# A change to a kernel

A Trainium2 kernel in raw Bass. Each change is traced through the code before it is run; then its result is given, and at the end why.

## The kernel

This version passes the check below.

~~~python
import concourse.bass as bass
from concourse import mybir
from concourse.alu_op_type import AluOpType
from contextlib import ExitStack
fp32 = mybir.dt.float32
i32 = mybir.dt.int32
ACT = mybir.ActivationFunctionType
BATCH, D, FIELDS = 512, 128, 26
NV = FIELDS + 1
TB = 128
TILES = BATCH // TB
N1, N2 = 512, 256
C1, C2 = N1 // 128, N2 // 128
QUADS, Q = 4, 32
SLOTS = NV - 1
ZC = -(-SLOTS // QUADS)
GRP = 4
GROUPS = -(-NV // GRP)
VPAD = 32
def members(g):
    return range(g * GRP, min((g + 1) * GRP, NV))
def pair_row(i):
    return D + i * (NV - 1) - i * (i - 1) // 2
def chunk_rows(c):
    return Q * min(QUADS, SLOTS - QUADS * c)
def dlrm_tower(nc, dense, ids, tables, w1, b1, w2, b2, w3, out):
    with ExitStack() as ctx:
        def sb(name, shape, dt=fp32):
            return ctx.enter_context(nc.sbuf_tensor(name, shape, dt))
        def pb(name, shape):
            return ctx.enter_context(nc.psum_tensor(name, shape, fp32))
        def sem(name):
            return ctx.enter_context(nc.semaphore(name))
        idx = sb("idx", [TB, TILES, FIELDS], i32)
        rows = sb("rows", [TB, NV, D])
        vecT = sb("vecT", [D, TB, VPAD])
        pairs = sb("pairs", [128, ZC, TB])
        ident = sb("ident", [128, 128])
        w1d = sb("w1d", [D, N1])
        w1e = sb("w1e", [D, N1])
        w1z = sb("w1z", [128, ZC, N1])
        w2s = sb("w2s", [128, C1, N2])
        w3s = sb("w3s", [128, C2])
        b1s = sb("b1s", [128, C1])
        b2s = sb("b2s", [128, C2])
        h1 = sb("h1", [128, C1, TB])
        h2 = sb("h2", [128, C2, TB])
        y = sb("y", [1, BATCH])
        turned = [pb(f"turned{k}", [128, GRP, TB]) for k in range(2)]
        gram = pb("gram", [128, TB // QUADS, Q])
        h1p = pb("h1p", [128, C1, TB])
        h2p = pb("h2p", [128, C2, TB])
        yp = pb("yp", [1, TB])
        ids_in = sem("ids_in")
        dense_in = sem("dense_in")
        w1z_in = sem("w1z_in")
        w1d_in = sem("w1d_in")
        small_in = sem("small_in")
        gathered = [sem(f"gathered{g}") for g in range(GROUPS)]
        ident_zero = sem("ident_zero")
        ident_ready = sem("ident_ready")
        w1z_zero = sem("w1z_zero")
        pairs_zero = sem("pairs_zero")
        w1d_ready = sem("w1d_ready")
        turn_done = sem("turn_done")
        vec_dve = sem("vec_dve")
        vec_act = sem("vec_act")
        gram_done = sem("gram_done")
        pairs_dve = sem("pairs_dve")
        pairs_act = sem("pairs_act")
        h1_done = sem("h1_done")
        h1_ready = sem("h1_ready")
        h2_done = sem("h2_done")
        h2_ready = sem("h2_ready")
        y_done = sem("y_done")
        y_ready = sem("y_ready")
        stored = sem("stored")
        block = ctx.enter_context(nc.Block())
        EVEN = len(range(0, GROUPS, 2))
        ODD = GROUPS - EVEN
        @block.sync
        def _(sp):
            sp.dma_start(idx[:, :, :], ids.rearrange("(t p) f -> p t f", p=TB)).then_inc(ids_in, 16)
            sp.dma_start(rows[:, 0, :], dense[0:TB, :]).then_inc(dense_in, 16)
            sp.dma_start(w1d[:, :], w1[0:D, :]).then_inc(w1d_in, 16)
            sp.dma_start(w1e[:, :], w1[w1.shape[0] - D:, :]).then_inc(w1d_in, 16)
            sp.wait_ge(w1z_zero, 1)
            for i in range(SLOTS):
                p = Q * (i % QUADS)
                n = NV - 1 - i
                sp.dma_start(w1z[p + i + 1:p + NV, i // QUADS, :],
                             w1[pair_row(i):pair_row(i) + n, :]).then_inc(w1z_in, 16)
            sp.dma_start(w2s[:, :, :], w2.rearrange("(c p) n -> p c n", p=128)).then_inc(small_in, 16)
            sp.dma_start(w3s[:, :], w3).then_inc(small_in, 16)
            sp.dma_start(b1s[:, :], b1).then_inc(small_in, 16)
            sp.dma_start(b2s[:, :], b2).then_inc(small_in, 16)
            with sp.Fori(1, TILES) as t:
                sp.wait_ge(turn_done, t * GROUPS - (GROUPS - 1))
                sp.dma_start(rows[:, 0, :], dense[bass.ds(t * TB, TB), :]).then_inc(dense_in, 16)
            sp.wait_ge(y_ready, TILES)
            sp.dma_start(out, y[:, :]).then_inc(stored, 16)
            sp.wait_ge(stored, 16)
        @block.gpsimd
        def _(pool):
            nc.gpsimd.memset(ident[:, :], 0.0).then_inc(ident_zero, 1)
            pool.wait_ge(ident_zero, 1)
            nc.gpsimd.affine_select(out=ident[:, :], in_=ident[:, :], compare_op=AluOpType.not_equal, fill=1.0,
                                    base=0, pattern=[[-1, 128]], channel_multiplier=1).then_inc(ident_ready, 1)
            pool.wait_ge(ids_in, 16)
            for t in range(TILES):
                for g in range(GROUPS):
                    if t > 0:
                        pool.wait_ge(turn_done, (t - 1) * GROUPS + g + 1)
                    for v in members(g):
                        if v == 0:
                            continue
                        pool.indirect_dma_start(rows[:, v, :], None, tables[v - 1][:, :],
                                                bass.IndirectOffsetOnAxis(ap=idx[:, t, v - 1:v], axis=0)
                                                ).then_inc(gathered[g], 16)
        @block.tensor
        def _(pe):
            def wait_bank(t, g, peeled):
                done, k = (vec_dve, EVEN) if g % 2 == 0 else (vec_act, ODD)
                n = t * k + g // 2
                if not (peeled and g < 2):
                    pe.wait_ge(done, n)
            def turn_tile(t, peeled=False):
                for g in range(GROUPS):
                    n = len([v for v in members(g) if v > 0])
                    pe.wait_ge(gathered[g], t * (16 * n) + 16 * n)
                    if g == 0:
                        pe.wait_ge(dense_in, t * 16 + 16)
                    wait_bank(t, g, peeled)
                    for v in members(g):
                        last = nc.tensor.transpose(turned[g % 2][:, v - g * GRP, :], rows[:, v, :], ident[:, :])
                    last.then_inc(turn_done, 1)
            def gram_tile(t, peeled=False):
                pe.wait_ge(vec_dve, t * EVEN + EVEN)
                pe.wait_ge(vec_act, t * ODD + ODD)
                for k in range(TB // QUADS):
                    for q in range(QUADS):
                        v = vecT[:, q * Q + k, :]
                        last = nc.tensor.matmul(gram[q * Q:q * Q + NV, k, 0:SLOTS], v[:, 0:NV], v[:, 0:SLOTS],
                                                start=True, stop=True)
                last.then_inc(gram_done, 1)
            def mlp_tile(t, peeled=False):
                for n in range(C1):
                    ns = slice(n * 128, (n + 1) * 128)
                    if n == 0 and peeled:
                        pe.wait_ge(w1d_ready, 1)
                    nc.tensor.matmul(h1p[:, n, :], w1d[:, ns], vecT[:, :, 0], start=True, stop=False)
                    if n == 0:
                        pe.wait_ge(pairs_dve, t + 1)
                        pe.wait_ge(pairs_act, t + 1)
                        if peeled:
                            pe.wait_ge(w1z_in, 16 * SLOTS)
                    for c in range(ZC):
                        k = chunk_rows(c)
                        last = nc.tensor.matmul(h1p[:, n, :], w1z[0:k, c, ns], pairs[0:k, c, :],
                                                start=False, stop=(c == ZC - 1))
                last.then_inc(h1_done, 1)
            def mlp2_tile(t, peeled=False):
                pe.wait_ge(h1_ready, t + 1)
                for m in range(C2):
                    for n in range(C1):
                        last = nc.tensor.matmul(h2p[:, m, :], w2s[:, n, m * 128:(m + 1) * 128], h1[:, n, :],
                                                start=(n == 0), stop=(n == C1 - 1))
                last.then_inc(h2_done, 1)
                pe.wait_ge(h2_ready, t + 1)
                for m in range(C2):
                    last = nc.tensor.matmul(yp[:, :], w3s[:, m:m + 1], h2[:, m, :],
                                            start=(m == 0), stop=(m == C2 - 1))
                last.then_inc(y_done, 1)
            pe.wait_ge(ident_ready, 1)
            turn_tile(0, True)
            gram_tile(0)
            mlp_tile(0, True)
            pe.wait_ge(small_in, 64)
            mlp2_tile(0)
            with pe.Fori(1, TILES) as t:
                turn_tile(t)
                gram_tile(t)
                mlp_tile(t)
                mlp2_tile(t)
        def pairs_copy(copy, s):
            for jm in range(QUADS):
                n = len(range(jm, SLOTS, QUADS))
                last = copy(pairs[jm * Q:jm * Q + NV, 0:n, s * Q:(s + 1) * Q],
                            gram[s * Q:s * Q + NV, :, jm:jm + (n - 1) * QUADS + 1:QUADS].rearrange("p k c -> p c k"))
            return last
        def vec_copy(copy, g):
            n = len(members(g))
            return copy(vecT[:, :, g * GRP:g * GRP + n].rearrange("p b v -> p v b"), turned[g % 2][:, 0:n, :])
        @block.vector
        def _(dve):
            nc.vector.memset(w1z[:, :, :], 0.0).then_inc(w1z_zero, 1)
            nc.vector.memset(pairs[:, :, :], 0.0).then_inc(pairs_zero, 1)
            dve.wait_ge(w1d_in, 32)
            nc.vector.tensor_tensor(w1d[:, :], w1d[:, :], w1e[:, :], AluOpType.add).then_inc(w1d_ready, 1)
            dve.wait_ge(pairs_zero, 1)
            def tile(t, peeled=False):
                for g in range(0, GROUPS, 2):
                    dve.wait_ge(turn_done, t * GROUPS + g + 1)
                    vec_copy(nc.vector.tensor_copy, g).then_inc(vec_dve, 1)
                dve.wait_ge(gram_done, t + 1)
                pairs_copy(nc.vector.tensor_copy, 0)
                pairs_copy(nc.vector.tensor_copy, 1).then_inc(pairs_dve, 1)
                dve.wait_ge(h2_done, t + 1)
                for m in range(C2):
                    last = nc.vector.tensor_scalar(h2[:, m, :], h2p[:, m, :], b2s[:, m:m + 1], 0.0,
                                                   AluOpType.add, AluOpType.max)
                last.then_inc(h2_ready, 1)
                dve.wait_ge(y_done, t + 1)
                nc.vector.tensor_copy(y[:, bass.ds(t * TB, TB)], yp[:, :]).then_inc(y_ready, 1)
            tile(0)
            with dve.Fori(1, TILES) as t:
                tile(t)
        @block.scalar
        def _(act):
            act.wait_ge(pairs_zero, 1)
            def tile(t, peeled=False):
                for g in range(1, GROUPS, 2):
                    act.wait_ge(turn_done, t * GROUPS + g + 1)
                    vec_copy(nc.scalar.copy, g).then_inc(vec_act, 1)
                act.wait_ge(gram_done, t + 1)
                pairs_copy(nc.scalar.copy, 2)
                pairs_copy(nc.scalar.copy, 3).then_inc(pairs_act, 1)
                act.wait_ge(h1_done, t + 1)
                for n in range(C1):
                    last = nc.scalar.activation(h1[:, n, :], h1p[:, n, :], ACT.Relu, bias=b1s[:, n:n + 1])
                last.then_inc(h1_ready, 1)
            act.wait_ge(small_in, 64)
            tile(0)
            with act.Fori(1, TILES) as t:
                tile(t)
INPUTS = (["r_dense_features", "ids"] + [f"tbl_{f}" for f in range(FIELDS)]
          + ["W_top1", "b_top1", "W_top2", "b_top2", "W_top3"])
def kernel(**inputs):
    import numpy as np
    import concourse.bacc as bacc
    from concourse import mybir
    from concourse.bass_utils import run_bass_kernel_spmd as run
    nc = bacc.Bacc("TRN2", target_bir_lowering=False, num_devices=1)
    arrays, ap = {}, {}
    for name in INPUTS:
        a = np.asarray(inputs[name])
        if name in ("b_top1", "b_top2", "W_top3"):
            a = a.reshape(-1, 128).T
        a = np.ascontiguousarray(a)
        arrays["in_" + name] = a
        ap[name] = nc.dram_tensor("in_" + name, a.shape, mybir.dt.from_np(a.dtype), kind="ExternalInput").ap()
    out = nc.dram_tensor("out_y", (1, BATCH), mybir.dt.float32, kind="ExternalOutput").ap()
    dlrm_tower(nc, ap["r_dense_features"], ap["ids"], [ap[f"tbl_{f}"] for f in range(FIELDS)],
               ap["W_top1"], ap["b_top1"], ap["W_top2"], ap["b_top2"], ap["W_top3"], out)
    r = run(nc, [arrays], core_ids=[0])
    return r.results[0]["out_y"].reshape(BATCH, 1)
~~~

## The check

Each version is built for the chip and then run in the instruction-level simulator with its race detector on. The run must end, and the outputs must be finite and agree with the reference within bounds. A version can fail by a data race, a semaphore race, a deadlock, NaN or inf, wrong values, a read of memory that it has not written, or a refusal by the build. The simulator fills memory that was never written with NaN and refuses most reads of bytes that still belong to an earlier tile. The race detector takes semaphore waits and drains, with what follows from them, as order. Queue order serves between TensorE's matmuls and transposes, except in the row-tile case below; on another engine it does not order a compute instruction's write after an earlier compute instruction's read, whatever the distance. It also counts as data races, when nothing orders them, two engines on one PSUM bank and 32-partition quadrant, reads included; two matmuls from different row tiles of one tiling mode into one bank and quadrant; and two Pool instructions in which different Q7 cores both read or both write the same 16 partitions, the cores being counted from each operand's start partition. A wait on an engine's compute instruction covers its earlier compute instructions. Most reads of SBUF or PSUM bytes last written under another tensor's name are refused, padding included.

## Change 1, to the kernel above

~~~diff
--- before.py
+++ after.py
@@ -3,6 +3,7 @@
 from concourse.alu_op_type import AluOpType
 from contextlib import ExitStack
 fp32 = mybir.dt.float32
+fp32r = mybir.dt.float32r
 i32 = mybir.dt.int32
 ACT = mybir.ActivationFunctionType
 BATCH, D, FIELDS = 512, 128, 26
@@ -15,15 +16,36 @@
 SLOTS = NV - 1
 ZC = -(-SLOTS // QUADS)
 GRP = 4
-GROUPS = -(-NV // GRP)
 VPAD = 32
-def members(g):
-    return range(g * GRP, min((g + 1) * GRP, NV))
+SHARE = 125
+PICKED = [6, 7, 8, 11, 12, 13, 14]
+EARLY = 2
+BATCH_K = 8
+GRAMS = TB // QUADS // BATCH_K
+def runs(vectors):
+    out = []
+    for v in vectors:
+        if out and out[-1][-1] == v - 1 and len(out[-1]) < GRP:
+            out[-1].append(v)
+        else:
+            out.append([v])
+    return out
+GROUPS = runs([v for v in range(1, NV) if v - 1 not in PICKED])
+NG = len(GROUPS)
+EVEN, ODD = len(GROUPS[0::2]), len(GROUPS[1::2])
+WHOLE = [0] + [f + 1 for f in PICKED]
+WHOLE_RUNS = runs(WHOLE)
 def pair_row(i):
     return D + i * (NV - 1) - i * (i - 1) // 2
 def chunk_rows(c):
     return Q * min(QUADS, SLOTS - QUADS * c)
-def dlrm_tower(nc, dense, ids, tables, w1, b1, w2, b2, w3, out):
+def dlrm_tower(nc, dense, ids, ids_by_field, tables, w1, b1, w2, b2, w3, out):
+    LOTS = {f: tables[f].shape[0] // SHARE for f in PICKED}
+    MOST = max(LOTS.values())
+    for f in PICKED:
+        assert LOTS[f] * SHARE == tables[f].shape[0]
+    NP = len(PICKED)
+    FIRST = [sum(LOTS[f] for f in PICKED[:m]) for m in range(NP)]
     with ExitStack() as ctx:
         def sb(name, shape, dt=fp32):
             return ctx.enter_context(nc.sbuf_tensor(name, shape, dt))
@@ -32,8 +54,16 @@
         def sem(name):
             return ctx.enter_context(nc.semaphore(name))
         idx = sb("idx", [TB, TILES, FIELDS], i32)
+        idb = sb("idb", [128, 2, BATCH], i32)
+        rowid = sb("rowid", [128, 2, MOST])
+        raw = sb("raw", [SHARE, 2, MOST, D])
+        hi = sb("hi", [SHARE, 2, MOST, D], fp32r)
+        lo = sb("lo", [SHARE, 2, MOST, D], fp32r)
+        onehot = sb("onehot", [SHARE, 2, MOST, BATCH], fp32r)
+        whole = sb("whole", [D, 1 + NP, BATCH])
+        drows = sb("drows", [TB, TILES, D])
         rows = sb("rows", [TB, NV, D])
-        vecT = sb("vecT", [D, TB, VPAD])
+        vecT = sb("vecT", [D, Q, QUADS, VPAD])
         pairs = sb("pairs", [128, ZC, TB])
         ident = sb("ident", [128, 128])
         w1d = sb("w1d", [D, N1])
@@ -47,24 +77,36 @@
         h2 = sb("h2", [128, C2, TB])
         y = sb("y", [1, BATCH])
         turned = [pb(f"turned{k}", [128, GRP, TB]) for k in range(2)]
-        gram = pb("gram", [128, TB // QUADS, Q])
-        h1p = pb("h1p", [128, C1, TB])
-        h2p = pb("h2p", [128, C2, TB])
-        yp = pb("yp", [1, TB])
+        gram = [pb(f"gram{k}", [128, BATCH_K, 128]) for k in range(2)]
+        acc = [pb(f"acc{k}", [128, C1 // 2, TB]) for k in range(2)]
+        h1p = [acc[n * 2 // C1][:, n % (C1 // 2), :] for n in range(C1)]
+        h2p = [acc[m][:, 0, :] for m in range(C2)]
+        yp = acc[0][0:1, 1, :]
+        picked_acc = [gram[k][:, 0:GRP, :].rearrange("p a b -> p (a b)") for k in range(2)]
         ids_in = sem("ids_in")
+        idb_in = [sem(f"idb_in{k}") for k in range(2)]
+        table_in = [sem(f"table_in{k}") for k in range(2)]
         dense_in = sem("dense_in")
         w1z_in = sem("w1z_in")
         w1d_in = sem("w1d_in")
         small_in = sem("small_in")
-        gathered = [sem(f"gathered{g}") for g in range(GROUPS)]
+        gathered = [sem(f"gathered{g}") for g in range(NG)]
         ident_zero = sem("ident_zero")
         ident_ready = sem("ident_ready")
+        rowid_ready = sem("rowid_ready")
         w1z_zero = sem("w1z_zero")
-        pairs_zero = sem("pairs_zero")
+        pads_zero = sem("pads_zero")
         w1d_ready = sem("w1d_ready")
+        hi_ready = sem("hi_ready")
+        lo_ready = sem("lo_ready")
+        onehot_ready = sem("onehot_ready")
+        picked = sem("picked")
+        whole_ready = sem("whole_ready")
+        dense_turned = sem("dense_turned")
         turn_done = sem("turn_done")
         vec_dve = sem("vec_dve")
         vec_act = sem("vec_act")
+        spread = sem("spread")
         gram_done = sem("gram_done")
         pairs_dve = sem("pairs_dve")
         pairs_act = sem("pairs_act")
@@ -76,163 +118,267 @@
         y_ready = sem("y_ready")
         stored = sem("stored")
         block = ctx.enter_context(nc.Block())
-        EVEN = len(range(0, GROUPS, 2))
-        ODD = GROUPS - EVEN
         @block.sync
         def _(sp):
             sp.dma_start(idx[:, :, :], ids.rearrange("(t p) f -> p t f", p=TB)).then_inc(ids_in, 16)
-            sp.dma_start(rows[:, 0, :], dense[0:TB, :]).then_inc(dense_in, 16)
+            def load_table(m):
+                f, k = PICKED[m], m % 2
+                if m >= 2:
+                    sp.wait_ge(lo_ready, m - 1)
+                    sp.wait_ge(onehot_ready, FIRST[m - 1])
+                src = tables[f].rearrange("(p c) d -> p c d", c=LOTS[f])
+                whole_shares = SHARE - SHARE % 15
+                for a, b in ((0, whole_shares), (whole_shares, SHARE)):
+                    sp.dma_start(raw[a:b, k, 0:LOTS[f], :], src[a:b, :, :]).then_inc(table_in[k], 16)
+                sp.dma_start(idb[:, k, :], ids_by_field[f:f + 1, :].to_broadcast([128, BATCH])).then_inc(idb_in[k], 16)
+            def load_w1z(i):
+                p, n = Q * (i % QUADS), NV - 1 - i
+                sp.dma_start(w1z[p + i + 1:p + NV, i // QUADS, :],
+                             w1[pair_row(i):pair_row(i) + n, :]).then_inc(w1z_in, 16)
+            load_table(0)
+            load_table(1)
+            sp.dma_start(drows[:, :, :], dense.rearrange("(t p) d -> p t d", p=TB)).then_inc(dense_in, 16)
             sp.dma_start(w1d[:, :], w1[0:D, :]).then_inc(w1d_in, 16)
             sp.dma_start(w1e[:, :], w1[w1.shape[0] - D:, :]).then_inc(w1d_in, 16)
-            sp.wait_ge(w1z_zero, 1)
-            for i in range(SLOTS):
-                p = Q * (i % QUADS)
-                n = NV - 1 - i
-                sp.dma_start(w1z[p + i + 1:p + NV, i // QUADS, :],
-                             w1[pair_row(i):pair_row(i) + n, :]).then_inc(w1z_in, 16)
-            sp.dma_start(w2s[:, :, :], w2.rearrange("(c p) n -> p c n", p=128)).then_inc(small_in, 16)
-            sp.dma_start(w3s[:, :], w3).then_inc(small_in, 16)
             sp.dma_start(b1s[:, :], b1).then_inc(small_in, 16)
             sp.dma_start(b2s[:, :], b2).then_inc(small_in, 16)
-            with sp.Fori(1, TILES) as t:
-                sp.wait_ge(turn_done, t * GROUPS - (GROUPS - 1))
-                sp.dma_start(rows[:, 0, :], dense[bass.ds(t * TB, TB), :]).then_inc(dense_in, 16)
+            sp.dma_start(w3s[:, :], w3).then_inc(small_in, 16)
+            sp.dma_start(w2s[:, :, :], w2.rearrange("(c p) n -> p c n", p=128)).then_inc(small_in, 16)
+            sp.wait_ge(w1z_zero, 1)
+            per = -(-SLOTS // (NP - 2))
+            for m in range(2, NP):
+                load_table(m)
+                for i in range((m - 2) * per, min((m - 1) * per, SLOTS)):
+                    load_w1z(i)
             sp.wait_ge(y_ready, TILES)
             sp.dma_start(out, y[:, :]).then_inc(stored, 16)
             sp.wait_ge(stored, 16)
         @block.gpsimd
         def _(pool):
+            for k, f in enumerate((PICKED[0], PICKED[1])):
+                c = sorted(set(LOTS.values()))[k] if k < len(set(LOTS.values())) else MOST
+                nc.gpsimd.iota(rowid[:, k, 0:c], pattern=[[1, c]], base=0, channel_multiplier=c,
+                               allow_small_or_imprecise_dtypes=True).then_inc(rowid_ready, 1)
             nc.gpsimd.memset(ident[:, :], 0.0).then_inc(ident_zero, 1)
             pool.wait_ge(ident_zero, 1)
             nc.gpsimd.affine_select(out=ident[:, :], in_=ident[:, :], compare_op=AluOpType.not_equal, fill=1.0,
                                     base=0, pattern=[[-1, 128]], channel_multiplier=1).then_inc(ident_ready, 1)
             pool.wait_ge(ids_in, 16)
             for t in range(TILES):
-                for g in range(GROUPS):
+                for g, group in enumerate(GROUPS):
                     if t > 0:
-                        pool.wait_ge(turn_done, (t - 1) * GROUPS + g + 1)
-                    for v in members(g):
-                        if v == 0:
-                            continue
+                        pool.wait_ge(turn_done, (t - 1) * NG + g + 1)
+                    for v in group:
                         pool.indirect_dma_start(rows[:, v, :], None, tables[v - 1][:, :],
                                                 bass.IndirectOffsetOnAxis(ap=idx[:, t, v - 1:v], axis=0)
                                                 ).then_inc(gathered[g], 16)
         @block.tensor
         def _(pe):
-            def wait_bank(t, g, peeled):
-                done, k = (vec_dve, EVEN) if g % 2 == 0 else (vec_act, ODD)
-                n = t * k + g // 2
-                if not (peeled and g < 2):
-                    pe.wait_ge(done, n)
-            def turn_tile(t, peeled=False):
-                for g in range(GROUPS):
-                    n = len([v for v in members(g) if v > 0])
-                    pe.wait_ge(gathered[g], t * (16 * n) + 16 * n)
-                    if g == 0:
-                        pe.wait_ge(dense_in, t * 16 + 16)
-                    wait_bank(t, g, peeled)
-                    for v in members(g):
-                        last = nc.tensor.transpose(turned[g % 2][:, v - g * GRP, :], rows[:, v, :], ident[:, :])
-                    last.then_inc(turn_done, 1)
-            def gram_tile(t, peeled=False):
+            def pick(m):
+                f, k = PICKED[m], m % 2
+                pe.wait_ge(hi_ready, m + 1)
+                pe.wait_ge(lo_ready, m + 1)
+                if m >= 2:
+                    pe.wait_ge(whole_ready, m)
+                for c in range(LOTS[f]):
+                    pe.wait_ge(onehot_ready, FIRST[m] + c + 1)
+                    nc.tensor.matmul(picked_acc[k], hi[:, k, c, :], onehot[:, k, c, :], start=(c == 0), stop=False)
+                    last = nc.tensor.matmul(picked_acc[k], lo[:, k, c, :], onehot[:, k, c, :],
+                                            start=False, stop=(c == LOTS[f] - 1))
+                last.then_inc(picked, 1)
+            def turn(t, g, free=True):
+                group = GROUPS[g]
+                pe.wait_ge(gathered[g], t * (16 * len(group)) + 16 * len(group))
+                if free:
+                    if g % 2 == 0:
+                        pe.wait_ge(vec_dve, t * EVEN + g // 2)
+                    else:
+                        pe.wait_ge(vec_act, t * ODD + g // 2)
+                for n, v in enumerate(group):
+                    last = nc.tensor.transpose(turned[g % 2][:, n, :], rows[:, v, :], ident[:, :])
+                last.then_inc(turn_done, 1)
+            def products(t):
                 pe.wait_ge(vec_dve, t * EVEN + EVEN)
                 pe.wait_ge(vec_act, t * ODD + ODD)
-                for k in range(TB // QUADS):
-                    for q in range(QUADS):
-                        v = vecT[:, q * Q + k, :]
-                        last = nc.tensor.matmul(gram[q * Q:q * Q + NV, k, 0:SLOTS], v[:, 0:NV], v[:, 0:SLOTS],
+                pe.wait_ge(spread, t + 1)
+                for n in range(GRAMS):
+                    if n >= 2:
+                        pe.wait_ge(pairs_dve, t * GRAMS + n - 1)
+                        pe.wait_ge(pairs_act, t * GRAMS + n - 1)
+                    for k in range(BATCH_K):
+                        four = vecT[:, n * BATCH_K + k, :, :]
+                        last = nc.tensor.matmul(gram[n % 2][:, k, 0:QUADS * SLOTS], four.rearrange("p s v -> p (s v)"),
+                                                four[:, :, 0:SLOTS],
                                                 start=True, stop=True)
-                last.then_inc(gram_done, 1)
-            def mlp_tile(t, peeled=False):
+                    last.then_inc(gram_done, 1)
+            def layers(t):
                 for n in range(C1):
                     ns = slice(n * 128, (n + 1) * 128)
-                    if n == 0 and peeled:
-                        pe.wait_ge(w1d_ready, 1)
-                    nc.tensor.matmul(h1p[:, n, :], w1d[:, ns], vecT[:, :, 0], start=True, stop=False)
+                    nc.tensor.matmul(h1p[n], w1d[:, ns], whole[:, 0, bass.ds(t * TB, TB)], start=True, stop=False)
                     if n == 0:
-                        pe.wait_ge(pairs_dve, t + 1)
-                        pe.wait_ge(pairs_act, t + 1)
-                        if peeled:
-                            pe.wait_ge(w1z_in, 16 * SLOTS)
+                        pe.wait_ge(pairs_dve, t * GRAMS + GRAMS)
+                        pe.wait_ge(pairs_act, t * GRAMS + GRAMS)
                     for c in range(ZC):
                         k = chunk_rows(c)
-                        last = nc.tensor.matmul(h1p[:, n, :], w1z[0:k, c, ns], pairs[0:k, c, :],
+                        last = nc.tensor.matmul(h1p[n], w1z[0:k, c, ns], pairs[0:k, c, :],
                                                 start=False, stop=(c == ZC - 1))
-                last.then_inc(h1_done, 1)
-            def mlp2_tile(t, peeled=False):
-                pe.wait_ge(h1_ready, t + 1)
+                    if n % (C1 // 2) == C1 // 2 - 1:
+                        last.then_inc(h1_done, 1)
                 for m in range(C2):
                     for n in range(C1):
-                        last = nc.tensor.matmul(h2p[:, m, :], w2s[:, n, m * 128:(m + 1) * 128], h1[:, n, :],
+                        if m == 0 and n % (C1 // 2) == 0:
+                            pe.wait_ge(h1_ready, t * 2 + n // (C1 // 2) + 1)
+                        last = nc.tensor.matmul(h2p[m], w2s[:, n, m * 128:(m + 1) * 128], h1[:, n, :],
                                                 start=(n == 0), stop=(n == C1 - 1))
-                last.then_inc(h2_done, 1)
-                pe.wait_ge(h2_ready, t + 1)
+                    last.then_inc(h2_done, 1)
+                pe.wait_ge(h2_ready, t * C2 + C2)
                 for m in range(C2):
-                    last = nc.tensor.matmul(yp[:, :], w3s[:, m:m + 1], h2[:, m, :],
-                                            start=(m == 0), stop=(m == C2 - 1))
+                    last = nc.tensor.matmul(yp, w3s[:, m:m + 1], h2[:, m, :], start=(m == 0), stop=(m == C2 - 1))
                 last.then_inc(y_done, 1)
             pe.wait_ge(ident_ready, 1)
-            turn_tile(0, True)
-            gram_tile(0)
-            mlp_tile(0, True)
+            pe.wait_ge(dense_in, 16)
+            for t in range(TILES):
+                last = nc.tensor.transpose(turned[1][:, t, :], drows[:, t, :], ident[:, :])
+            last.then_inc(dense_turned, 1)
+            for m in range(NP):
+                pick(m)
+                if 1 <= m <= NG:
+                    if m == 2:
+                        pe.wait_ge(whole_ready, 1)
+                    turn(0, m - 1, free=(m > 2))
+            for g in range(NP - 1, NG):
+                turn(0, g)
+            pe.wait_ge(whole_ready, 1 + NP)
+            pe.wait_ge(w1d_ready, 1)
+            pe.wait_ge(w1z_in, 16 * SLOTS)
             pe.wait_ge(small_in, 64)
-            mlp2_tile(0)
-            with pe.Fori(1, TILES) as t:
-                turn_tile(t)
-                gram_tile(t)
-                mlp_tile(t)
-                mlp2_tile(t)
-        def pairs_copy(copy, s):
+            with pe.Fori(0, TILES - 1) as t:
+                products(t)
+                for g in range(EARLY):
+                    turn(t + 1, g)
+                layers(t)
+                for g in range(EARLY, NG):
+                    turn(t + 1, g)
+            products(TILES - 1)
+            layers(TILES - 1)
+        def pairs_copy(copy, s, n):
             for jm in range(QUADS):
-                n = len(range(jm, SLOTS, QUADS))
-                last = copy(pairs[jm * Q:jm * Q + NV, 0:n, s * Q:(s + 1) * Q],
-                            gram[s * Q:s * Q + NV, :, jm:jm + (n - 1) * QUADS + 1:QUADS].rearrange("p k c -> p c k"))
+                slots = len(range(jm, SLOTS, QUADS))
+                a = s * SLOTS + jm
+                last = copy(pairs[jm * Q:jm * Q + NV, 0:slots, s * Q + n * BATCH_K:s * Q + (n + 1) * BATCH_K],
+                            gram[n % 2][s * Q:s * Q + NV, :, a:a + (slots - 1) * QUADS + 1:QUADS]
+                            .rearrange("p k c -> p c k"))
             return last
         def vec_copy(copy, g):
-            n = len(members(g))
-            return copy(vecT[:, :, g * GRP:g * GRP + n].rearrange("p b v -> p v b"), turned[g % 2][:, 0:n, :])
+            v, n = GROUPS[g][0], len(GROUPS[g])
+            return copy(vecT[:, :, :, v:v + n].rearrange("p k s v -> p v s k"),
+                        turned[g % 2][:, 0:n, :].rearrange("p v (s k) -> p v s k", k=Q))
         @block.vector
         def _(dve):
+            def split_and_mark(m):
+                f, k = PICKED[m], m % 2
+                dve.wait_ge(hi_ready, m + 1)
+                if m >= 2:
+                    dve.wait_ge(picked, m - 1)
+                nc.vector.tensor_tensor(lo[:, k, 0:LOTS[f], :], raw[:, k, 0:LOTS[f], :],
+                                        hi[:, k, 0:LOTS[f], :].bitcast(fp32), AluOpType.subtract).then_inc(lo_ready, 1)
+                dve.wait_ge(idb_in[k], 16 * (m // 2 + 1))
+                kind = sorted(set(LOTS.values())).index(LOTS[f])
+                for c in range(LOTS[f]):
+                    nc.vector.tensor_scalar(onehot[:, k, c, :], idb[0:SHARE, k, :], rowid[0:SHARE, kind, c:c + 1],
+                                            None, AluOpType.is_equal).then_inc(onehot_ready, 1)
+            def group_copies(t, groups):
+                for g in groups:
+                    dve.wait_ge(turn_done, t * NG + g + 1)
+                    vec_copy(nc.vector.tensor_copy, g).then_inc(vec_dve, 1)
+            def pair_copies(t):
+                for n in range(GRAMS):
+                    dve.wait_ge(gram_done, t * GRAMS + n + 1)
+                    pairs_copy(nc.vector.tensor_copy, 0, n)
+                    pairs_copy(nc.vector.tensor_copy, 1, n).then_inc(pairs_dve, 1)
+            def ends(t):
+                for m in range(C2):
+                    dve.wait_ge(h2_done, t * C2 + m + 1)
+                    nc.vector.tensor_scalar(h2[:, m, :], h2p[m], b2s[:, m:m + 1], 0.0,
+                                            AluOpType.add, AluOpType.max).then_inc(h2_ready, 1)
+                dve.wait_ge(y_done, t + 1)
+                nc.vector.tensor_copy(y[:, bass.ds(t * TB, TB)], yp).then_inc(y_ready, 1)
+            nc.vector.memset(vecT[:, :, :, NV:VPAD], 0.0)
+            nc.vector.memset(pairs[:, :, :], 0.0).then_inc(pads_zero, 1)
+            dve.wait_ge(rowid_ready, 2)
+            split_and_mark(0)
             nc.vector.memset(w1z[:, :, :], 0.0).then_inc(w1z_zero, 1)
-            nc.vector.memset(pairs[:, :, :], 0.0).then_inc(pairs_zero, 1)
+            for m in range(1, NP):
+                split_and_mark(m)
+                if m >= 2 and m % 2 == 0 and m - 2 < NG:
+                    group_copies(0, [m - 2])
+            group_copies(0, [g for g in range(0, NG, 2) if g > NP - 3])
             dve.wait_ge(w1d_in, 32)
             nc.vector.tensor_tensor(w1d[:, :], w1d[:, :], w1e[:, :], AluOpType.add).then_inc(w1d_ready, 1)
-            dve.wait_ge(pairs_zero, 1)
-            def tile(t, peeled=False):
-                for g in range(0, GROUPS, 2):
-                    dve.wait_ge(turn_done, t * GROUPS + g + 1)
-                    vec_copy(nc.vector.tensor_copy, g).then_inc(vec_dve, 1)
-                dve.wait_ge(gram_done, t + 1)
-                pairs_copy(nc.vector.tensor_copy, 0)
-                pairs_copy(nc.vector.tensor_copy, 1).then_inc(pairs_dve, 1)
-                dve.wait_ge(h2_done, t + 1)
-                for m in range(C2):
-                    last = nc.vector.tensor_scalar(h2[:, m, :], h2p[:, m, :], b2s[:, m:m + 1], 0.0,
-                                                   AluOpType.add, AluOpType.max)
-                last.then_inc(h2_ready, 1)
-                dve.wait_ge(y_done, t + 1)
-                nc.vector.tensor_copy(y[:, bass.ds(t * TB, TB)], yp[:, :]).then_inc(y_ready, 1)
-            tile(0)
-            with dve.Fori(1, TILES) as t:
-                tile(t)
+            with dve.Fori(0, TILES - 1) as t:
+                pair_copies(t)
+                group_copies(t + 1, range(0, EARLY, 2))
+                ends(t)
+                group_copies(t + 1, range(EARLY + EARLY % 2, NG, 2))
+            pair_copies(TILES - 1)
+            ends(TILES - 1)
         @block.scalar
         def _(act):
-            act.wait_ge(pairs_zero, 1)
-            def tile(t, peeled=False):
-                for g in range(1, GROUPS, 2):
-                    act.wait_ge(turn_done, t * GROUPS + g + 1)
+            def upper(m):
+                f, k = PICKED[m], m % 2
+                act.wait_ge(table_in[k], 32 * (m // 2 + 1))
+                if m >= 2:
+                    act.wait_ge(picked, m - 1)
+                nc.scalar.copy(hi[:, k, 0:LOTS[f], :], raw[:, k, 0:LOTS[f], :]).then_inc(hi_ready, 1)
+            def keep(m):
+                act.wait_ge(picked, m + 1)
+                nc.scalar.copy(whole[:, 1 + m, :], picked_acc[m % 2]).then_inc(whole_ready, 1)
+            def spread_whole(t):
+                at = 0
+                for run in WHOLE_RUNS:
+                    last = nc.scalar.copy(vecT[:, :, :, run[0]:run[-1] + 1].rearrange("p k s v -> p v s k"),
+                                          whole[:, at:at + len(run), bass.ds(t * TB, TB)]
+                                          .rearrange("p v (s k) -> p v s k", k=Q))
+                    at += len(run)
+                last.then_inc(spread, 1)
+            def group_copies(t, groups):
+                for g in groups:
+                    act.wait_ge(turn_done, t * NG + g + 1)
                     vec_copy(nc.scalar.copy, g).then_inc(vec_act, 1)
-                act.wait_ge(gram_done, t + 1)
-                pairs_copy(nc.scalar.copy, 2)
-                pairs_copy(nc.scalar.copy, 3).then_inc(pairs_act, 1)
-                act.wait_ge(h1_done, t + 1)
-                for n in range(C1):
-                    last = nc.scalar.activation(h1[:, n, :], h1p[:, n, :], ACT.Relu, bias=b1s[:, n:n + 1])
-                last.then_inc(h1_ready, 1)
+            def pair_copies(t):
+                for n in range(GRAMS):
+                    act.wait_ge(gram_done, t * GRAMS + n + 1)
+                    pairs_copy(nc.scalar.copy, 2, n)
+                    pairs_copy(nc.scalar.copy, 3, n).then_inc(pairs_act, 1)
+            def hidden(t):
+                for half in range(2):
+                    act.wait_ge(h1_done, t * 2 + half + 1)
+                    for n in range(half * C1 // 2, (half + 1) * C1 // 2):
+                        last = nc.scalar.activation(h1[:, n, :], h1p[n], ACT.Relu, bias=b1s[:, n:n + 1])
+                    last.then_inc(h1_ready, 1)
+            upper(0)
+            act.wait_ge(dense_turned, 1)
+            nc.scalar.copy(whole[:, 0, :], turned[1][:, :, :].rearrange("p a b -> p (a b)")).then_inc(whole_ready, 1)
+            upper(1)
+            for m in range(NP):
+                keep(m)
+                if m + 2 < NP:
+                    upper(m + 2)
+                if m >= 2 and m % 2 == 0 and m - 1 < NG:
+                    group_copies(0, [m - 1])
+            group_copies(0, [g for g in range(1, NG, 2) if g > NP - 2])
+            act.wait_ge(whole_ready, 1 + NP)
+            act.wait_ge(pads_zero, 1)
             act.wait_ge(small_in, 64)
-            tile(0)
-            with act.Fori(1, TILES) as t:
-                tile(t)
+            spread_whole(0)
+            with act.Fori(0, TILES - 1) as t:
+                pair_copies(t)
+                spread_whole(t + 1)
+                group_copies(t + 1, range(1, EARLY, 2))
+                hidden(t)
+                group_copies(t + 1, range(EARLY + 1 - EARLY % 2, NG, 2))
+            pair_copies(TILES - 1)
+            hidden(TILES - 1)
 INPUTS = (["r_dense_features", "ids"] + [f"tbl_{f}" for f in range(FIELDS)]
           + ["W_top1", "b_top1", "W_top2", "b_top2", "W_top3"])
 def kernel(**inputs):
@@ -249,8 +395,10 @@
         a = np.ascontiguousarray(a)
         arrays["in_" + name] = a
         ap[name] = nc.dram_tensor("in_" + name, a.shape, mybir.dt.from_np(a.dtype), kind="ExternalInput").ap()
+    arrays["in_ids_by_field"] = np.ascontiguousarray(arrays["in_ids"].T)
+    ids_by_field = nc.dram_tensor("in_ids_by_field", (FIELDS, BATCH), mybir.dt.int32, kind="ExternalInput").ap()
     out = nc.dram_tensor("out_y", (1, BATCH), mybir.dt.float32, kind="ExternalOutput").ap()
-    dlrm_tower(nc, ap["r_dense_features"], ap["ids"], [ap[f"tbl_{f}"] for f in range(FIELDS)],
+    dlrm_tower(nc, ap["r_dense_features"], ap["ids"], ids_by_field, [ap[f"tbl_{f}"] for f in range(FIELDS)],
                ap["W_top1"], ap["b_top1"], ap["W_top2"], ap["b_top2"], ap["W_top3"], out)
     r = run(nc, [arrays], core_ids=[0])
     return r.results[0]["out_y"].reshape(BATCH, 1)
~~~

### Trace

1. Hunks in order.
- Constants: `fp32r`, `SHARE`, `PICKED`, `EARLY`, `BATCH_K`, `GRAMS`; `GROUPS` becomes a list of runs; `WHOLE` is new.
- Signature: `ids_by_field`, `LOTS`, `MOST`, `FIRST`.
- SBUF: `idb`, `rowid`, `raw`, `hi`, `lo`, `onehot`, `whole`, `drows` are new; `vecT` becomes `[D, Q, QUADS, VPAD]`.
- PSUM: two `gram`, two `acc`; `h1p`, `h2p`, `yp`, `picked_acc` are views.
- Semaphores: staging ones added, `pairs_zero` becomes `pads_zero`.
- SP: table loads in two slots, `w1z` loads interleaved.
- Pool: two iotas; gathers only for unpicked fields.
- PE: `pick`, `turn`, `products`, `layers`.
- DVE and ACT: split, one-hot, keep, spread, batched pair copies.
- Host: transposed ids.

2. Index lists. The unpicked vectors are 1-6, 10, 11, 16-26, so the runs are [1-4], [5,6], [10,11], [16-19], [20-23], [24-26]: NG=6, EVEN=ODD=3. `WHOLE` is 0,7,8,9,12..15 with runs [0], [7-9], [12-15], and `at` is 0,1,4, matching `whole[:, 1 + m, :]`. All 27 vectors are filled once.

3. Selection arithmetic. `"(p c) d -> p c d"` puts table row p*LOTS+c at `raw[p, c]`. The iota gives `rowid[p, kind, c]` = p*LOTS+c. `onehot` compares the broadcast ids with that, so the 125 partitions and LOTS columns cover each row once. The product `hi`/`lo` times `onehot` lands as [128, 512] in the first bank of `gram[k]`: 4*128 fp32 = 2 KiB. Each group opens with `start=(c == 0)` and nothing else enters that bank. `hi + lo` restores the value that rounding `hi` loses, up to the rounding of `lo`. More than two LOTS kinds would break `kind`; table sizes are not printed.

4. Do staging slots get overwritten early? For m=2, SP waits `lo_ready` 1 and `onehot_ready` FIRST[1]=LOTS of table 0; that covers both readers of `raw`, since `lo` waited for `hi_ready`, and the reader of `idb`. ACT's `upper(2)` waits `picked` 1, so PE has read `hi`; PE had waited `lo_ready`, so DVE's read of `hi` is done too. DVE's `lo` and `onehot` writes wait the same. For m=6, the values are `lo_ready` 5, FIRST[5], `picked` 5. `table_in[k]` gets 32 per table and the next pair is issued only after the previous wait was met. The Trainium skill warns about two in-flight DMAs on one semaphore; here each wait is for the sum of all issued, so the full count is meaningful.

5. `picked_acc` reuse: `whole_ready` is 1 after the dense copy and m+2 after `keep(m)`. `pick(m)` waits m, which is `keep(m-2)`. `products(0)` comes after `whole_ready` 8. That closes the bank conflict there.

6. Could the prologue deadlock? PE: dense transposes, pick 0, pick 1, turn 0, pick 2, turn 1, pick 3, turn 2, and so on to pick 6, turn 5.
- DVE: split 0, `w1z` memset, split 1, split 2 (needs `picked` 1), copy g0 (`turn_done` 1), split 3, split 4 (`picked` 3), copy g2 (`turn_done` 3), split 5, split 6 (`picked` 5), copy g4.
- ACT: upper 0, dense copy, upper 1, keep 0, upper 2, keep 1, upper 3, keep 2, upper 4, copy g1 (`turn_done` 2), keep 3, upper 5, keep 4, upper 6, copy g3 (`turn_done` 4), keep 5, keep 6, copy g5.
- Turn 2 wants `vec_dve` 1, posted before split 3; turn 3 wants `vec_act` 1, posted after keep 2. SP's `w1z_zero` wait needs only split 0, whose loads were already issued.
Every wait looks backwards. `per` is 6, and m=2..6 issue i=0..25, so `w1z_in` reaches 416.

7. `turned[1]` first holds dense; turn 1 waits `whole_ready` 1. Turn 2 waits g0's copy. In the loop, turn(t+1,0) waits `vec_dve` (t+1)*3, the last even copy of tile t; turn(t+1,5) waits `vec_act` (t+1)*3+2. Rows are regathered only after `turn_done` (t-1)*6+g+1. Sound.

8. Product layout: sample s*32+k sits at `vecT[:, k, s, :]`, and `vec_copy` writes it with "(s k)". The matmul gives row s*32+v, column s'*26+j; the copy takes rows s*32..+26 and columns from s*26+jm step 4, the last being 78+25=103 of 104 written. Output columns are s*32+n*8..+7. The diagonal blocks are right. Stationary padding 27..31 is zeroed by DVE before any `vec_dve` increment, so PE's wait covers it. The output names 104 elements while the moving operand is 4 by 26; the counts agree, though whether the builder demands equal dimension counts is not shown.

9. `gram` slots: each 4 KiB over two banks, and no matmul output crosses a bank. For n=2 PE waits `pairs_dve` and `pairs_act` t*4+1; n=3 waits t*4+2. The next tile's n=0 follows `layers`, which waited t*4+4. DVE reads quadrants 0,1 and ACT 2,3: the Trainium skill's PSUM page says different quadrants of one bank do not collide.

10. DVE no longer waits on its own `pairs` memset. Is the later `pairs` write ordered? `gram_done` 1 follows PE's wait on `spread` 1, which follows ACT's `pads_zero` wait. The order exists transitively. Later `pairs` writes wait `gram_done` of t+1, which covers PE's reads in layers(t).

11. `vecT` rewrite. DVE's copy of (t+1, 0) waits `turn_done` (t+1)*6+1, a transpose behind all products(t). ACT's spread(t+1) follows `gram_done` t*4+4. `whole` read by ACT itself is guarded by `act.wait_ge(whole_ready, 1 + NP)`. All closed.

12. `acc`: `h1p` 0,1 are in acc0 and 2,3 in acc1. ACT reads acc0 after `h1_done` 2t+1 while PE writes acc1; PE writes `h2p[0]` in acc0 after `h1_ready` 2t+1 while ACT reads acc1; DVE reads acc0 while PE writes acc1. Each is safe if the two 1 KiB tensors lie in different banks, and a conflict if they share one. Padded to banks the total is 2+4+2=8 banks, exactly all. The raw allocator's padding is not printed, so this stays an uncertainty, not a finding. `yp` in acc0 is written after `h2_ready` 2t+2. DVE's `yp` read precedes its copies of groups 2 and 4, and products(t+1) waits `vec_dve` for those, so `h1p[0]` of t+1 cannot meet it. `h1p` 0 finishes accumulating before `h1p` 1's start clears the bank's bits.

13. Loop crossing: DVE does pair copies, g0 of t+1, ends(t), g2, g4; ACT pair copies, spread, g1, hidden(t), g3, g5; PE products, turns 0,1, layers, turns 2-5. The orders match, so no cycle. `h1` and `h2` rewrites wait on `h1_done` and `h2_done`, behind PE's previous reads. DVE's `b2s` read follows `small_in` 64 through PE.

14. Operands: `hi`, `lo`, `onehot` are written as fp32r by ACT and DVE and read by PE as such; DVE's `bitcast(fp32)` keeps the same tensor. Copies have three free dimensions. The two iotas start at partition 0, so no Q7 cores cross.

15. Space: the fixed buffers come to about 83 KiB, and staging costs 7168 bytes per MOST. About 208 KiB is usable, so MOST up to 17 fits. Table sizes are not printed, so the total cannot be formed.

16. No certain fault was found. The riskiest access is PE writing one `acc` while ACT or DVE reads the other, resting on separate banks; PE's rewrites inside each are closed by `h1_ready`, `h2_ready` and, after `yp`, `vec_dve`. After that come builder legality and table sizes. The forecast is a pass, with a bank conflict or a build refusal as the main alternatives.

Verdict before the run: it passes the check (chance of passing: 73 in 100).

### Result

The version passed the check.

## Why change 1 passed

A near version failed with a data race:

~~~text
PsumBankConflict: PSUM bank conflict (core 0): Activation READ(h1p) and the earlier PE WRITE(h1p) both use PSUM bank 6, partitions 0-31, and nothing orders them: the earlier instruction is PE instruction #198 and engine Activation is only synchronized with PE instructions through #189.
Prior Instruction I-720 :  PE Matmult out=[dt.float32@h1p_set+256:[[512, 128], [1, 128]]] in=[dt.float32@whole_set:R[PE_tmp_698][[4096, 128], [1, 128]], dt.float32@w1d_set+256:[[512, 128], [1, 128]]] start_tensor_calc=True stop_tensor_calc=False tile_size=(128, 128) tile_position=(0, 0) 
[cut]
~~~

From that version to this one (the hunks that bear on the fault; one other is left out):

~~~diff
--- before.py
+++ after.py
@@ -79,7 +79,8 @@
         turned = [pb(f"turned{k}", [128, GRP, TB]) for k in range(2)]
         gram = [pb(f"gram{k}", [128, BATCH_K, 128]) for k in range(2)]
-        h1p = pb("h1p", [128, C1, TB])
-        h2p = pb("h2p", [128, C2, TB])
-        yp = h2p[0:1, 0, :]
+        acc = [pb(f"acc{k}", [128, C1 // 2, TB]) for k in range(2)]
+        h1p = [acc[n * 2 // C1][:, n % (C1 // 2), :] for n in range(C1)]
+        h2p = [acc[m][:, 0, :] for m in range(C2)]
+        yp = acc[0][0:1, 1, :]
         picked_acc = [gram[k][:, 0:GRP, :].rearrange("p a b -> p (a b)") for k in range(2)]
         ids_in = sem("ids_in")
@@ -214,5 +215,5 @@
                 for n in range(C1):
                     ns = slice(n * 128, (n + 1) * 128)
-                    nc.tensor.matmul(h1p[:, n, :], w1d[:, ns], whole[:, 0, bass.ds(t * TB, TB)], start=True, stop=False)
+                    nc.tensor.matmul(h1p[n], w1d[:, ns], whole[:, 0, bass.ds(t * TB, TB)], start=True, stop=False)
                     if n == 0:
                         pe.wait_ge(pairs_dve, t * GRAMS + GRAMS)
@@ -220,15 +221,16 @@
                     for c in range(ZC):
                         k = chunk_rows(c)
-                        last = nc.tensor.matmul(h1p[:, n, :], w1z[0:k, c, ns], pairs[0:k, c, :],
+                        last = nc.tensor.matmul(h1p[n], w1z[0:k, c, ns], pairs[0:k, c, :],
                                                 start=False, stop=(c == ZC - 1))
-                    last.then_inc(h1_done, 1)
+                    if n % (C1 // 2) == C1 // 2 - 1:
+                        last.then_inc(h1_done, 1)
                 for m in range(C2):
                     for n in range(C1):
-                        if m == 0:
-                            pe.wait_ge(h1_ready, t * C1 + n + 1)
-                        last = nc.tensor.matmul(h2p[:, m, :], w2s[:, n, m * 128:(m + 1) * 128], h1[:, n, :],
+                        if m == 0 and n % (C1 // 2) == 0:
+                            pe.wait_ge(h1_ready, t * 2 + n // (C1 // 2) + 1)
+                        last = nc.tensor.matmul(h2p[m], w2s[:, n, m * 128:(m + 1) * 128], h1[:, n, :],
                                                 start=(n == 0), stop=(n == C1 - 1))
-                last.then_inc(h2_done, 1)
-                pe.wait_ge(h2_ready, t + 1)
+                    last.then_inc(h2_done, 1)
+                pe.wait_ge(h2_ready, t * C2 + C2)
                 for m in range(C2):
                     last = nc.tensor.matmul(yp, w3s[:, m:m + 1], h2[:, m, :], start=(m == 0), stop=(m == C2 - 1))
@@ -351,7 +352,9 @@
                     pairs_copy(nc.scalar.copy, 3, n).then_inc(pairs_act, 1)
             def hidden(t):
-                for n in range(C1):
-                    act.wait_ge(h1_done, t * C1 + n + 1)
-                    nc.scalar.activation(h1[:, n, :], h1p[:, n, :], ACT.Relu, bias=b1s[:, n:n + 1]).then_inc(h1_ready, 1)
+                for half in range(2):
+                    act.wait_ge(h1_done, t * 2 + half + 1)
+                    for n in range(half * C1 // 2, (half + 1) * C1 // 2):
+                        last = nc.scalar.activation(h1[:, n, :], h1p[n], ACT.Relu, bias=b1s[:, n:n + 1])
+                    last.then_inc(h1_ready, 1)
             upper(0)
             act.wait_ge(dense_turned, 1)
~~~

The risk is PE filling one part of the hidden-layer accumulator while ACT drains another. `acc = [pb(f"acc{k}", [128, C1 // 2, TB]) for k in range(2)]` puts `h1p[0]`, `h1p[1]` in one tensor and `h1p[2]`, `h1p[3]` in the other. `h1_done` rises once per half, so ACT reads `acc[0]` while PE writes `acc[1]`. PE returns to `acc[0]` for `h2p[0]` only after `h1_ready` reaches t*2+1.

In the near version `h1p` was one tensor of 4*128*4 = 2048 bytes, one bank, with `h1_done` per `n`. ACT therefore read one column block while PE wrote others. The message names bank 6 and PE #198, writing `h1p_set+256`, which is `n = 2`, with ACT synchronized only through #189. If matmuls number consecutively, #189 ends `n = 0`: eight for `n = 1`, then #198. ACT's read was then likely of `n = 0`.

The deciding rule is on the Trainium skill's PSUM page and in the check: two engines on one bank and quadrant need order, even at disjoint columns. The kernel before the change had a 2 KiB `h1p` too, but raised `h1_done` once, after all four blocks. Separate banks for the two 1 KiB `acc` tensors follow from the pass; the allocator's rule is not printed.

On a chip. No chip run of this version is shown, and a pass in the simulator leaves that open.

The trace in hindsight. The forecast was right. Step 12 decided it, apart from the bank placement of the two `acc` tensors, which rested on the unprinted allocator. Step 15's "staging costs 7168 bytes per MOST" omits `rowid`: with its 8 bytes it is 7176, and 17 still fits. Step 14's "Copies have three free dimensions" holds for the `vecT` copies; the pair copies have two. The pass settles, for the simulator and build, the doubts on bank placement, the operand shapes of step 8, the LOTS kinds of step 3 and the space. Table sizes stay unprinted.

To carry over. When a change signals an accumulator's parts separately so another engine can drain early, check that the part being read and the part being written lie in different PSUM banks or quadrants; disjoint columns of one bank do not suffice.
